# Re-staging of the quantise and third-layernorm software pipeline in the tail of the decoder layer (Vector, Scalar and GpSimd schedules)

A Trainium2 kernel in raw Bass, reviewed for correctness before it was run.

## The reference

~~~python
import numpy as np
import jax
import jax.numpy as jnp
def _softmax(x, axis=-1):
    return jax.nn.softmax(x, axis=axis)
def _gelu(x):
    return jax.nn.gelu(x, approximate=True)
def _silu(x):
    return jax.nn.silu(x)
def _sigmoid(x):
    return jax.nn.sigmoid(x)
def _layernorm(x, axis=-1, eps=1e-05):
    m = jnp.mean(x, axis=axis, keepdims=True)
    v = jnp.var(x, axis=axis, keepdims=True)
    return (x - m) / jnp.sqrt(v + eps)
def _scatter_add(tgt, idx, src, axis=0):
    return tgt.at[idx].add(src)
def _segment_sum(src, seg, n):
    return jax.ops.segment_sum(src, seg, n)
kernel_name = 'mk_decoder_preln_d1_seqx_r4_df1a2f'
def setup_inputs(seed: int=0):
    np.random.seed(seed)
    _w = jnp.asarray
    def _rec_inputs():
        import jax
        import jax.numpy as jnp
        _rk = jax.random.key(seed)
        x = -0.000125 + 0.9999 * jax.random.normal(jax.random.fold_in(_rk, 1), (2, 512, 1024), jnp.float32)
        _lenS = 512 - jax.random.randint(jax.random.fold_in(_rk, 7), (2,), 0, max(1, 512 // 4) + 1, jnp.int32)
        _lenS2 = 1024 - jax.random.randint(jax.random.fold_in(_rk, 8), (2,), 0, max(1, 1024 // 4) + 1, jnp.int32)
        _ctx_4096P = jax.random.normal(jax.random.fold_in(_rk, 11), (2, 16, 1024), jnp.float32)
        _ctx_4096c = jax.random.dirichlet(jax.random.fold_in(_rk, 511), 0.3 * jnp.ones((16,), jnp.float32), (2, 1024))
        _ctx_4096t = jnp.einsum('bsk,bkd->bsd', _ctx_4096c, _ctx_4096P)
        _ctx_4096t = _ctx_4096t * jax.lax.rsqrt(jnp.mean(jnp.square(_ctx_4096t)) + 1e-12) * 0.953939
        ctx_4096 = -5.72187e-05 + 0.999849 * (_ctx_4096t + 0.3 * jax.random.normal(jax.random.fold_in(_rk, 611), (2, 1024, 1024), jnp.float32))
        return (x, ctx_4096)
    x, ctx_4096 = _rec_inputs()
    def _L0_attn_setup():
        import jax, jax.numpy as jnp
        import numpy as np
        B, S, HID = (1, 512, 1024)
        H, HK, D = (32, 8, 128)
        L = D // 4
        key = jax.random.key(seed)
        ks = jax.random.split(key, 7)
        s = 0.02
        return {'hidden_states': jax.random.normal(ks[0], (B, S, HID), jnp.float32), 'Wq': jax.random.normal(ks[1], (H * D, HID), jnp.float32) * s, 'Wk_down': jax.random.normal(ks[2], (HK * L, HID), jnp.float32) * s, 'Wv_down': jax.random.normal(ks[3], (HK * L, HID), jnp.float32) * s, 'Wk_up': jax.random.normal(ks[4], (HK * D, HK * L), jnp.float32) * s, 'Wv_up': jax.random.normal(ks[5], (HK * D, HK * L), jnp.float32) * s, 'Wo': jax.random.normal(ks[6], (HID, H * D), jnp.float32) * s}
    _L0_attn_all = _L0_attn_setup()
    _L0_attn_in = {k: v for k, v in _L0_attn_all.items() if k in ('Wq', 'Wk_down', 'Wv_down', 'Wk_up', 'Wv_up', 'Wo')}
    del _L0_attn_all
    def _L0_xattn_setup():
        import jax, jax.numpy as jnp
        import numpy as np
        QMIN = 0.0
        QMAX = 255.0
        def fake_quant(x, scale, zp):
            s = scale.reshape(())
            z = zp.reshape(())
            q = jnp.clip(jnp.round(x / s + z), QMIN, QMAX)
            return (q - z) * s
        key = jax.random.key(seed)
        k1, k2 = jax.random.split(key)
        B, M, K, N = (4, 512, 1024, 1024)
        x1 = jax.random.normal(k1, (B, M, K), dtype=jnp.float32)
        x2 = jax.random.normal(k2, (B, K, N), dtype=jnp.float32)
        x1_scale = jnp.full((1,), 8.0 / 255.0, dtype=jnp.float32)
        x1_zp = jnp.full((1,), 128.0, dtype=jnp.float32)
        x2_scale = jnp.full((1,), 8.0 / 255.0, dtype=jnp.float32)
        x2_zp = jnp.full((1,), 128.0, dtype=jnp.float32)
        return {'x1': x1, 'x2': x2, 'x1_scale': x1_scale, 'x1_zp': x1_zp, 'x2_scale': x2_scale, 'x2_zp': x2_zp}
    _L0_xattn_all = _L0_xattn_setup()
    _L0_xattn_in = {k: v for k, v in _L0_xattn_all.items() if k in ('x1_scale', 'x1_zp', 'x2_scale', 'x2_zp')}
    del _L0_xattn_all
    def _L0_ffn_setup():
        import jax, jax.numpy as jnp
        import numpy as np
        IN_F = 1024
        OUT_F = 1024
        RANK = 8
        NUM_EXPERTS = 64
        TOP_K = 16
        ROUTER_DIM = 16
        ALPHA = 32
        SCALING = ALPHA / TOP_K
        BOTTLENECK = NUM_EXPERTS * RANK
        key = jax.random.key(seed)
        ks = jax.random.split(key, 5)
        x = jax.random.normal(ks[0], (4, 1024, IN_F), dtype=jnp.float32)
        bound_a = float(np.sqrt(6.0 / IN_F))
        A_w = jax.random.uniform(ks[1], (BOTTLENECK, IN_F), jnp.float32, -bound_a, bound_a)
        B_w = jax.random.normal(ks[2], (OUT_F, BOTTLENECK), dtype=jnp.float32) * 0.02
        Wq_w = jax.random.normal(ks[3], (ROUTER_DIM, IN_F), dtype=jnp.float32) * 0.02
        keys = jax.random.normal(ks[4], (NUM_EXPERTS, ROUTER_DIM), dtype=jnp.float32) * 0.01
        return {'x': x, 'A_w': A_w, 'B_w': B_w, 'Wq_w': Wq_w, 'keys': keys}
    _L0_ffn_all = _L0_ffn_setup()
    _L0_ffn_in = {k: v for k, v in _L0_ffn_all.items() if k in ('A_w', 'B_w', 'Wq_w', 'keys')}
    del _L0_ffn_all
    return {'x': x, 'ctx_4096': ctx_4096, 'L0_attn_Wq': _L0_attn_in['Wq'], 'L0_attn_Wk_down': _L0_attn_in['Wk_down'], 'L0_attn_Wv_down': _L0_attn_in['Wv_down'], 'L0_attn_Wk_up': _L0_attn_in['Wk_up'], 'L0_attn_Wv_up': _L0_attn_in['Wv_up'], 'L0_attn_Wo': _L0_attn_in['Wo'], 'L0_xattn_x1_scale': _L0_xattn_in['x1_scale'], 'L0_xattn_x1_zp': _L0_xattn_in['x1_zp'], 'L0_xattn_x2_scale': _L0_xattn_in['x2_scale'], 'L0_xattn_x2_zp': _L0_xattn_in['x2_zp'], 'L0_ffn_A_w': _L0_ffn_in['A_w'], 'L0_ffn_B_w': _L0_ffn_in['B_w'], 'L0_ffn_Wq_w': _L0_ffn_in['Wq_w'], 'L0_ffn_keys': _L0_ffn_in['keys']}
def reference(x, ctx_4096, L0_attn_Wq, L0_attn_Wk_down, L0_attn_Wv_down, L0_attn_Wk_up, L0_attn_Wv_up, L0_attn_Wo, L0_xattn_x1_scale, L0_xattn_x1_zp, L0_xattn_x2_scale, L0_xattn_x2_zp, L0_ffn_A_w, L0_ffn_B_w, L0_ffn_Wq_w, L0_ffn_keys):
    import jax
    import jax.numpy as jnp
    def _L0_attn_ref(hidden_states, Wq, Wk_down, Wv_down, Wk_up, Wv_up, Wo):
        import jax, jax.numpy as jnp
        import numpy as np
        B, S, HID = (1, 512, 1024)
        H, HK, D = (32, 8, 128)
        L = D // 4
        b, s, _ = hidden_states.shape
        q = (hidden_states @ Wq.T).reshape(b, s, H, D).transpose(0, 2, 1, 3)
        kc = (hidden_states @ Wk_down.T).reshape(b, s, HK, L).transpose(0, 2, 1, 3)
        vc = (hidden_states @ Wv_down.T).reshape(b, s, HK, L).transpose(0, 2, 1, 3)
        lat = jnp.concatenate([kc, vc], axis=-1).reshape(b, s, HK * 2 * L)
        k_cmp, v_cmp = jnp.split(lat, 2, axis=-1)
        k = (k_cmp @ Wk_up.T).reshape(b, s, HK, D).transpose(0, 2, 1, 3)
        v = (v_cmp @ Wv_up.T).reshape(b, s, HK, D).transpose(0, 2, 1, 3)
        n_rep = H // HK
        k = jnp.repeat(k, n_rep, axis=1)
        v = jnp.repeat(v, n_rep, axis=1)
        scale = 1.0 / jnp.sqrt(jnp.asarray(D, hidden_states.dtype))
        scores = jnp.einsum('bhqd,bhkd->bhqk', q, k) * scale
        causal = jnp.tril(jnp.ones((s, s), dtype=bool))
        scores = jnp.where(causal, scores, jnp.asarray(-1000000000.0, scores.dtype))
        attn = jax.nn.softmax(scores, axis=-1)
        out = jnp.einsum('bhqk,bhkd->bhqd', attn, v)
        out = out.transpose(0, 2, 1, 3).reshape(b, s, H * D)
        return out @ Wo.T
    def _L0_xattn_ref(x1, x2, x1_scale, x1_zp, x2_scale, x2_zp):
        import jax, jax.numpy as jnp
        import numpy as np
        QMIN = 0.0
        QMAX = 255.0
        def fake_quant(x, scale, zp):
            s = scale.reshape(())
            z = zp.reshape(())
            q = jnp.clip(jnp.round(x / s + z), QMIN, QMAX)
            return (q - z) * s
        q1 = fake_quant(x1, x1_scale, x1_zp)
        q2 = fake_quant(x2, x2_scale, x2_zp)
        return jnp.matmul(q1, q2)
    def _L0_ffn_ref(x, A_w, B_w, Wq_w, keys):
        import jax, jax.numpy as jnp
        import numpy as np
        IN_F = 1024
        OUT_F = 1024
        RANK = 8
        NUM_EXPERTS = 64
        TOP_K = 16
        ROUTER_DIM = 16
        ALPHA = 32
        SCALING = ALPHA / TOP_K
        BOTTLENECK = NUM_EXPERTS * RANK
        q = jnp.einsum('bsd,rd->bsr', x, Wq_w)
        scores = jnp.einsum('bsr,er->bse', q, keys)
        top_vals, top_idx = jax.lax.top_k(scores, TOP_K)
        top_w = jax.nn.softmax(top_vals, axis=-1)
        gate = jnp.sum(jax.nn.one_hot(top_idx, NUM_EXPERTS, dtype=top_w.dtype) * top_w[..., None], axis=-2)
        z = jnp.einsum('bsd,nd->bsn', x, A_w)
        z = z.reshape(*z.shape[:-1], NUM_EXPERTS, RANK)
        z_gated = (z * gate[..., None]).reshape(*z.shape[:-2], BOTTLENECK)
        out = jnp.einsum('bsn,on->bso', z_gated, B_w) * SCALING
        return out
    x = x + _L0_attn_ref(_layernorm(x, axis=-1), L0_attn_Wq, L0_attn_Wk_down, L0_attn_Wv_down, L0_attn_Wk_up, L0_attn_Wv_up, L0_attn_Wo)
    x = x + _L0_xattn_ref(_layernorm(x, axis=-1), ctx_4096, L0_xattn_x1_scale, L0_xattn_x1_zp, L0_xattn_x2_scale, L0_xattn_x2_zp)
    x = x + _L0_ffn_ref(_layernorm(x, axis=-1), L0_ffn_A_w, L0_ffn_B_w, L0_ffn_Wq_w, L0_ffn_keys)
    return x
_drawn_inputs = setup_inputs
def setup_inputs(seed=0):
    import zlib
    import numpy as np
    out = dict(_drawn_inputs(seed))
    spreads = {}
    factors = {'L0_attn_Wq': 7.002,
     'L0_attn_Wk_up': 6.804,
     'L0_ffn_A_w': 8.0,
     'L0_ffn_B_w': 8.0,
     'L0_ffn_Wq_w': 8.0,
     'L0_ffn_keys': 8.0}
    for name, (base, spread) in spreads.items():
        noise = np.random.default_rng([zlib.crc32(name.encode()), seed]).standard_normal(out[name].shape)
        drawn = base * np.exp(spread * noise) if base else spread * noise
        out[name] = jnp.asarray(drawn.astype(out[name].dtype))
    for name, factor in factors.items():
        out[name] = (out[name] * factor).astype(out[name].dtype)
    return out
~~~

## The kernel before

This version passed the check below.

Parts that the change does not touch are left out, as marked.

~~~python
from contextlib import ExitStack
import concourse.bass as bass
from concourse import mybir
ALU = mybir.AluOpType
ACT = mybir.ActivationFunctionType
F32 = mybir.dt.float32
F16 = mybir.dt.float16
BF16 = mybir.dt.bfloat16
P = 128
BATCH, SEQ, DIM = 2, 512, 1024
TOK = BATCH * SEQ
TT = TOK // P
KT = DIM // P
HEADS, KV_HEADS, HD = 32, 8, 128
GROUP = HEADS // KV_HEADS
LAT = HD // 4
QT = SEQ // P
HALF = 512
CTX_K, CTX_N = 1024, 1024
EXPERTS, RANK, TOP_K, ROUTER = 64, 8, 16, 16
BOTTLE = EXPERTS * RANK
BT = BOTTLE // P
EPS = 1e-5
S_H = 2.0 ** 8
S_W = 2.0 ** 8
S_LAT = 2.0 ** 6
S_K = 2.0 ** 4
S_V = 2.0 ** 6
S_Q = 2.0 ** 4
S_P = 2.0 ** 8
S_O = 2.0 ** 6
LAT_OUT = S_LAT / (S_H * S_W)
K_OUT = S_K / (S_LAT * S_W)
V_OUT = S_V / (S_LAT * S_W)
Q_OUT = S_Q / (S_H * S_W)
O_OUT = S_O / (S_P * S_V)
WO_OUT = 1.0 / (S_O * S_W)
SOFTMAX = HD ** -0.5 / (S_Q * S_K)
MASKED = -1.0e30
S_AT = {3: 0, 2: 4 * P, 0: 7 * P, 1: 8 * P}
S_BANKS = ((3,), (2, 0), (1,))
S_BLOCKS = 10
S_COLS = S_BLOCKS * P
O_AT = {q: (QT - 1 - q) * P for q in range(QT)}
PV_BANK = 5
WO_BANK = (6, 7)
DOWN_BANK = (4, 5, 6, 7)
PAIRS = TT // 2
S_Z = 2.0 ** 4
Z_OUT = S_Z / (S_H * S_W)
ROUTER_OUT = 1.0 / (S_H * S_W)
FFN_OUT = (32 / TOP_K) / (S_Z * S_W)
ROUND = 2.0 ** 23
CENTRE = 128.0
QMAX = 255.0
TAKEN = -3.0e38
CTX_CHUNKS = BATCH * CTX_K // P
TURN_BANK = 0
X_BANK = (1, 2)
H_BANK = (3, 4)
Z_BANK = 5
SMALL_BANK = 6
ZT_BANK = 7
COLUMN_BANK = (3, 4)
SECOND_X_BANK = (Z_BANK, ZT_BANK)
def x_banks(t):
    return SECOND_X_BANK if t == 1 else X_BANK
R_COL, S_COL = 0, P
STEPS_AHEAD = 2
ROUND_AHEAD = 3
UNITS = GROUP * BATCH
WO_CHUNKS = 2 * TT
WO_STEP = 4
LEAD = 2
LAG = 2
PAIR_UNITS = 4
DOWN = 4
H_BLOCK = {"B11": 0, "B21": 1, "B22": 2, "T4": 3, "T1": 4, "T2": 5, "T3": 6}
RIGHT = ("B11", "T2", "B21", "T3", "T1", "T4", "B22")
SUMS = ((1, 0, 1), (2, 0, 0), (3, 1, 2), (4, 2, 0), (4, 1, 1), (5, 2, 2), (6, 1, 1))
STEP_SUMS = ((0,), (1, 2), (3, 4, 5), (6,))
UNIT_ORDER = (0, 3, 2, 1)
UNIT_SUM = {0: 1, 3: 3, 2: 5, 1: 6}
STEP_UNITS = ((), (0,), (3, 2), (1,))
STEP_PRODUCTS = ((0, 1), (2, 3), (4, 5), (6,))
BLOCK_SLOT = (0, 1, 2, 3, 0, 1, 2)
A11, A12, A21, A22 = range(4)
Q_BANK = (4, 3)
CYCLES = 2 * KV_HEADS - 1
SUM_TMP = 3
T_ORDER = (("T1", 0, 3), ("T2", 1, 5), ("T4", 2, 7), ("T3", 3, 10))
T_OPS = 10
KV_ORDER = tuple(range(1, KV_HEADS)) + (0,)
KV_USES = (("k", 0), ("v", 0), ("k", 1), ("v", 1))
PLAIN_Q = 4
def kv_bank(v):
    return v % 8 if v < 28 else v - 28
def kv_before(v):
    return v + 1 if v < 28 else v + 5
def kv_done(v):
    return 2 * DOWN + v + 1 + (PLAIN_Q if v >= 28 else 0)
def q_slot(half, unit):
    return (unit, (0, 3, 2, 1)[unit])[half]
# ... lines 104 to 113 left out
LAST_WO = wo_number(KV_HEADS - 1, UNITS, 0) - 1
# ... lines 115 to 121 left out
SIDE = 3
B_PIECES = 2 * BT
def decoder_layer(nc, x, ctx_in, wq, wdown, wup, wo, a_w, b_w, router_w, keys, quant, ctx_whole, b_whole, kv_whole, out):
    ctx = ExitStack()
    def sb(name, shape, dt):
        return ctx.enter_context(nc.sbuf_tensor(name, shape, dt))
    def sem(name):
        return ctx.enter_context(nc.semaphore(name))
    with ctx:
        ps = ctx.enter_context(nc.psum_tensor("ps", [P, 8, HALF], F32))
        x_sb = sb("x_sb", [P, TT, DIM], F32)
        h_b = sb("h_b", [P, len(H_BLOCK), 2, KT // 2, SEQ], F16)
        k_t = sb("k_t", [P, 2, TOK], F16)
        v_sb = sb("v_sb", [P, 2, BATCH, QT, HD], F16)
        wq_in = sb("wq_in", [P, 4, HALF], F32)
        wq_sb = sb("wq_sb", [P, 4, 2, HALF], F16)
        q_tmp = sb("q_tmp", [P, 4, SEQ], F32)
        wo_in = sb("wo_in", [P, 2, DIM], F32)
# ... lines 140 to 150 left out
        row_inv = sb("row_inv", [P, 2, QT], F32)
        stats = sb("stats", [P, 3 * TT, 2, 6], F32)
        mean_var = sb("mean_var", [P, 3 * TT, 2], F32)
        var_eps = sb("var_eps", [P, 3 * TT], F32)
# ... lines 155 to 158 left out
        minus_half = sb("minus_half", [P, 1], F32)
        b_out = sb("b_out", [P, 2, HALF], F16)
        side_in = sb("side_in", [P, CTX_N], F32)
        side_out = sb("side_out", [P, 2, CTX_N], BF16)
# ... lines 163 to 166 left out
        inv_scale = sb("inv_scale", [P, 2], F32)
        both_scales = sb("both_scales", [P, 1], F32)
        shift = sb("shift", [P, 2], F32)
        shift_scaled = sb("shift_scaled", [P, 3], F32)
# ... lines 171 to 321 left out
        def _(sp):
            sp.dma_start(x_sb[:, 0, :], x[0]).then_inc(x_loaded[0], 16)
            for n in range(DOWN):
                sp.dma_start(x_sb[:, n + 1, :], x[n + 1]).then_inc(x_loaded[n + 1], 16)
                sp.dma_start(down_in[:, n, :], wdown[n]).then_inc(down_loaded[n], 16)
            for t in range(DOWN + 1, TT):
                sp.dma_start(x_sb[:, t, :], x[t]).then_inc(x_loaded[t], 16)
            for n in range(3):
                sp.dma_start(up_in[:, n, :], wup[KV_ORDER[n]]).then_inc(up_loaded[n], 16)
# ... lines 331 to 334 left out
            def load_wq(place, head):
                half = place % 2
                sp.dma_start(wq_in[:, place, :], wq[head][:, half * HALF:(half + 1) * HALF]).then_inc(wq_loaded[place], 16)
            for place in range(4):
                load_wq(place, place // 2)
# ... lines 340 to 475 left out
            for t in range(TT):
                sp.wait_ge(out_done, 2 * t + 2)
                sp.dma_start(out[t], x_sb[:, t, :]).then_inc(stored, 16)
            sp.wait_ge(stored, 16 * TT)
        @block.gpsimd
        def _(pool):
# ... lines 482 to 495 left out
            def part_sums(n):
# ... lines 497 to 499 left out
                def lo(block):
                    return block[:, 1, n, :]
                chain = ((0, hi(b12), ALU.subtract, hi(b11)), (0, None, ALU.add, lo(b12)), (0, None, ALU.subtract, lo(b11)),
                         (1, hi(b22), ALU.subtract, q_tmp[:, 0, :]), (1, None, ALU.add, lo(b22)),
                         (2, hi(b21), ALU.subtract, q_tmp[:, 1, :]), (2, None, ALU.add, lo(b21)),
                         (3, hi(b22), ALU.subtract, hi(b12)), (3, None, ALU.add, lo(b22)), (3, None, ALU.subtract, lo(b12)))
                for i, (place, left_, op, right) in enumerate(chain):
                    done = T_OPS * n + i
# ... lines 508 to 511 left out
                    at = q_tmp[:, place, :]
                    nc.gpsimd.tensor_tensor(at, at if left_ is None else left_, right, op).then_inc(t_op, 1)
            pool.wait_ge(ht_lo, 2 * TT)
            for n in range(KT // 2):
                part_sums(n)
            def wq_sum_1(m):
# ... lines 518 to 522 left out
                pool.sem_inc(pool_passed)
                nc.gpsimd.tensor_tensor(q_tmp[:, SUM_TMP, :], wq_in[:, A21, :], wq_in[:, A22, :], ALU.add)\
                    .then_inc(wq_summed, 1)
                pool.wait_ge(wq_summed, 4 * m + 1)
# ... lines 527 to 553 left out
            def add_chunk(g, n, b):
                pool.wait_ge(side_read, SIDE * g + 2 * n + 1)
                pool.sem_inc(pool_passed)
                at = ctx_sum[:, b, :]
                nc.gpsimd.tensor_tensor(at, at, side_out[:, n, :], ALU.add).then_inc(ctx_summed, 1)
                pool.wait_ge(ctx_summed, 2 * g + n + 2)
                pool.sem_inc(pool_passed)
            def group(g, b):
                last = kind_of(g) == "last"
                for u in range(UNITS):
                    m = 2 * g + u // PAIR_UNITS
                    pool.wait_ge(inv_done, UNITS * g + u + 1)
                    pool.sem_inc(pool_passed)
                    for q in range(QT):
                        at = prob[:, u % 2, S_AT[q]:S_AT[q] + (q + 1) * P]
                        ins = nc.gpsimd.tensor_scalar(at, at, row_inv[:, u % 2, q:q + 1], S_P, ALU.mult, ALU.mult)
                    ins.then_inc(prob_normed, 1)
                    if u % PAIR_UNITS == 0 and not (last and u >= PAIR_UNITS):
                        wq_sum_4(m)
                    if u % PAIR_UNITS == 2 and not last:
                        wq_sum_1(m + 1)
                    if u % PAIR_UNITS == 3 and not last:
                        wq_sum_2(m + 1)
                    if u == 1:
                        clip(2 * g)
                    if u == 3:
                        add_chunk(g, 0, b)
                    if u == 6:
                        clip(2 * g + 1)
                    if u == 7:
                        add_chunk(g, 1, b)
            with pool.Fori(0, KV_HEADS // 2) as g:
                group(g, 0)
            with pool.Fori(KV_HEADS // 2, KV_HEADS - 1) as g:
                group(g, 1)
            group(KV_HEADS - 1, 1)
            n = TT
            for i in range(-ROUND_AHEAD, TT):
                for t, k in ((i, 2), (i + ROUND_AHEAD, 1)):
                    if 0 <= t < TT:
                        n += 1
                        pool.wait_ge(var_done, n)
                        nc.gpsimd.tensor_tensor(rstd0[:, k * TT + t:k * TT + t + 1], var_eps[:, k * TT + t:k * TT + t + 1],
                                                minus_half[:, :], ALU.pow).then_inc(pow_done, 1)
        @block.scalar
        def _(act):
            def split_hi(dst, src, signal, scale):
                nc.scalar.activation(dst, src, ACT.Copy, scale=scale).then_inc(signal, 1)
            def block_split(i, place, slot):
                split_hi(wq_sb[:, slot, 0, :], place, wq_hi, S_W)
            def block(i, g, u, step):
                m = 2 * g + u // PAIR_UNITS
                behind = None if i < 2 or not (kind_of(g) == "first" and u < PAIR_UNITS) else True
                if i == 2:
                    act.wait_ge(wq_loaded[A12], 16 * m + 32)
                    if behind:
                        act.wait_ge(gen_done, 2 * DOWN + 28 + PLAIN_Q)
                    else:
                        act.wait_ge(prod_done, 7 * m)
                    place = wq_in[:, A12, :]
                if i == 3:
                    act.wait_ge(wq_summed, 4 * m + 2)
                    if not behind:
                        act.wait_ge(prod_done, 7 * m - 3)
                    place = wq_in[:, A21, :]
                if i == 4:
# ... lines 620 to 639 left out
            def wo_split(g, n):
# ... lines 641 to 644 left out
                elif n < 2:
                    act.wait_ge(wo_done, wo_number(g, 1, 3))
                else:
                    act.wait_ge(wo_done, wo_number(g, 5, 3))
                split_hi(wo_sb[:, n, 0, :], wo_in[:, n % 2, :], wo_hi, S_W)
# ... lines 650 to 665 left out
            def ln1_apply(t):
                if t >= 2:
                    act.wait_ge(ln_turned, 2 * (t - 1))
                act.wait_ge(rstd_done, t + 1)
                nc.scalar.activation(hn[:, t % 2, :], x_sb[:, t, :], ACT.Identity, bias=ln_bias[:, t:t + 1],
                                     scale=rstd1[:, 2, t:t + 1]).then_inc(ln_done, 1)
            def down_hi(n):
# ... lines 673 to 750 left out
            def copy_p1(g, u):
                m = 2 * g + u // PAIR_UNITS
                act.wait_ge(prod_done, 7 * m + 1)
                if not (kind_of(g) == "first" and u < PAIR_UNITS):
                    act.wait_ge(q_lo, 4 * m + 2)
                else:
                    act.wait_ge(t_lo, 16)
                split_hi(q_tmp[:, 0, :], ps[:, Q_BANK[0], :], p1_copied, Q_OUT)
# ... lines 759 to 827 left out
                group(g)
            group(KV_HEADS - 1)
            p_split(KV_HEADS - 1, UNITS - 1)
            wo_split(KV_HEADS - 1, 3)
            for n in range(UNITS - LAG, UNITS):
                o_split(KV_HEADS - 1, n)
            def scale_rows(t):
                act.wait_ge(ln2_done, t + 1)
                if t >= 2:
                    act.wait_ge(x_rounded, t - 1)
                nc.scalar.activation(hn[:, t % 2, :], x_sb[:, t, :], ACT.Identity, bias=x_bias[:, t:t + 1],
                                     scale=x_scale[:, 1, t:t + 1]).then_inc(x_affine, 1)
            def sum_rows(t):
                act.wait_ge(x_rounded, t + 1)
                nc.scalar.activation(side_out[:, t % 2, :], x_q[:, t % 2, :], ACT.Identity, scale=shift_scaled[:, 1:2],
                                     accum_out=row_term[:, t:t + 1]).then_inc(row_summed, 1)
            act.wait_ge(ctx_stored, 16 * CTX_CHUNKS)
            act.wait_ge(ctx_summed, CTX_CHUNKS + 1)
            for t in range(STEPS_AHEAD):
                scale_rows(t)
            def copy_turned(t):
                act.wait_ge(x_turned, t + 1)
                nc.scalar.activation(x_qt[:, t % 2, :], ps[:, TURN_BANK, :].bitcast(BF16), ACT.Copy).then_inc(x_qt_copied, 1)
            copy_turned(0)
            sum_rows(0)
            copy_turned(1)
            sum_rows(1)
            scale_rows(2)
            for i in range(0, TT + STEPS_AHEAD):
                if 0 <= i - 1 < TT:
                    t = i - 1
                    act.wait_ge(r_done, t + 1)
                    nc.scalar.activation(r_q[:, t % 2, :], ps[0:2 * ROUTER, SMALL_BANK, R_COL:R_COL + P], ACT.Copy,
                                         scale=ROUTER_OUT).then_inc(r_copied, 1)
                if 0 <= i < TT:
                    act.wait_ge(rstd3_done, i + 1)
                    if i >= 2:
                        act.wait_ge(h3_turned, 2 * (i - 1))
                    nc.scalar.activation(h3[i % 2], x_sb[:, i, :], ACT.Identity, bias=h3_bias[:, i:i + 1],
                                         scale=rstd1[:, 2, 2 * TT + i:2 * TT + i + 1]).then_inc(h3_done, 1)
                if 1 <= i and i + 1 < TT:
                    copy_turned(i + 1)
                if 0 <= i - 1 < TT:
                    t = i - 1
                    act.wait_ge(s_done, t + 1)
                    nc.scalar.activation(score[:, t % 2, :], ps[:, SMALL_BANK, S_COL:S_COL + EXPERTS], ACT.Copy)\
                        .then_inc(s_copied, 1)
                    act.wait_ge(best_done, t + 1)
                    nc.scalar.activation(weight[:, t % 2, :], score[:, t % 2, :], ACT.Exp, bias=neg_best[:, t % 2:t % 2 + 1])\
                        .then_inc(weighted, 1)
                if 1 <= i and i + 1 < TT:
                    sum_rows(i + 1)
                if i + ROUND_AHEAD < TT:
                    scale_rows(i + ROUND_AHEAD)
                if 0 <= i < TT:
                    for j in range(2):
                        act.wait_ge(h3_turned, 2 * i + j + 1)
                        if j == 0 and i >= 2:
                            act.wait_ge(z_done, i - 1)
                        split_hi(h3_t[:, i % 2, 0, j * HALF:(j + 1) * HALF], ps[:, H_BANK[j], :], h3_hi, S_H)
                if 0 <= i - 1 < TT:
                    t = i - 1
                    act.wait_ge(z_turned, t + 1)
                    split_hi(z_t[:, t % 2, 0, :], ps[:, ZT_BANK, :], zt_hi, 1.0)
        @block.vector
        def _(dve):
            newtons = [0]
            def link(ins):
                newtons[0] += 1
                ins.then_inc(newton, 1)
                dve.wait_ge(newton, newtons[0])
            def split_lo(dst, src, hi, signal, scale):
                nc.vector.scalar_tensor_tensor(dst, src, scale, hi, ALU.mult, ALU.subtract).then_inc(signal, 1)
            variances = [0]
            def ln_stats(k, t):
                n = k * TT + t
                for j in range(2):
                    ins = nc.vector.bn_stats(stats[:, n, j, :], x_sb[:, t, j * HALF:(j + 1) * HALF])
                link(ins)
                return ln_variance(n)
            def ln_variance(n):
                link(nc.vector.bn_aggr(mean_var[:, n, :], stats[:, n, :, :].rearrange("p a b -> p (a b)")))
                nc.vector.tensor_scalar(var_eps[:, n:n + 1], mean_var[:, n, 1:2], EPS, None, ALU.add).then_inc(var_done, 1)
                variances[0] += 1
                return variances[0]
            def ln_rstd(k, t, turn):
                n = k * TT + t
                dve.wait_ge(pow_done, turn)
                link(nc.vector.tensor_tensor(rstd1[:, 0, n:n + 1], rstd0[:, n:n + 1], rstd0[:, n:n + 1], ALU.mult))
                link(nc.vector.tensor_scalar(rstd1[:, 1, n:n + 1], rstd1[:, 0, n:n + 1], var_eps[:, n:n + 1], -0.5,
                                             ALU.mult, ALU.mult))
                return nc.vector.scalar_tensor_tensor(rstd1[:, 2, n:n + 1], rstd1[:, 1, n:n + 1], 1.5, rstd0[:, n:n + 1],
                                                      ALU.add, ALU.mult)
            def ln1_rstd(t, turn):
                link(ln_rstd(0, t, turn))
                nc.vector.scalar_tensor_tensor(ln_bias[:, t:t + 1], mean_var[:, t, 0:1], -1.0, rstd1[:, 2, t:t + 1],
                                               ALU.mult, ALU.mult).then_inc(rstd_done, 1)
            def ln1_stats(t):
                dve.wait_ge(x_loaded[t], 16)
# ... lines 927 to 935 left out
            def latent_lo(b, hp):
                dve.wait_ge(gen_hi, b * DOWN + hp + 1)
                for half in range(2):
                    for j in range(2):
                        src, (hi, lo) = latent_views(b, hp, half, j)
                        ins = nc.vector.scalar_tensor_tensor(lo, src, LAT_OUT, hi, ALU.mult, ALU.subtract)
                ins.then_inc(gen_read, 1)
            def down_lo(n):
# ... lines 944 to 975 left out
            dve.wait_ge(quant_loaded, 16)
            link(nc.vector.reciprocal(inv_scale[:, 0:1], quant_sb[:, 0:1]))
            link(nc.vector.reciprocal(inv_scale[:, 1:2], quant_sb[:, 2:3]))
            link(nc.vector.tensor_tensor(both_scales[:, :], quant_sb[:, 0:1], quant_sb[:, 2:3], ALU.mult))
            for n in range(2):
                link(nc.vector.tensor_scalar(shift[:, n:n + 1], quant_sb[:, 2 * n + 1:2 * n + 2], -1.0, CENTRE,
                                             ALU.mult, ALU.add))
            for n in range(2):
                link(nc.vector.tensor_scalar(shift_scaled[:, n:n + 1], shift[:, n:n + 1], both_scales[:, :], None, ALU.mult))
            link(nc.vector.tensor_scalar(shift_scaled[:, 2:3], shift_scaled[:, 0:1], shift[:, 1:2], float(CTX_K),
                                         ALU.mult, ALU.mult))
# ... lines 987 to 1026 left out
            def combine(g, u, n):
# ... lines 1028 to 1039 left out
                nc.vector.scalar_tensor_tensor(q_tmp[:, dst, :], ps[:, Q_BANK[product % 2], :], Q_OUT, q_tmp[:, src, :],
                                               ALU.mult, ALU.add).then_inc(combined, 1)
            def q_part(g, u, unit):
                half = u // PAIR_UNITS
# ... lines 1044 to 1053 left out
            def wo_add(number, bank, c):
                dve.wait_ge(wo_done, number)
                t, half = c // 2, c % 2
                at = x_sb[:, t, half * HALF:(half + 1) * HALF]
                nc.vector.scalar_tensor_tensor(at, ps[:, bank, :], WO_OUT, at, ALU.mult, ALU.add).then_inc(wo_read, 1)
            def step_add(g, u, i):
                chunks = wo_span(kind_of(g) == "first", u)[2]
                if len(chunks):
                    wo_add(wo_number(g, u, i), WO_BANK[i % 2], chunks[i])
            def maxima(g, u):
# ... lines 1064 to 1077 left out
                nc.vector.tensor_scalar(neg_max[:, u % 2, :], row_max[:, u % 2, :], -SOFTMAX, None,
                                        ALU.mult).then_inc(scores_read, 1)
            def p_split(g, n):
                dve.wait_ge(p_hi, UNITS * g + n + 1)
# ... lines 1082 to 1134 left out
            def column_add(b):
                for j in range(2):
                    dve.wait_ge(column_done, 2 * b + j + 1)
                    nc.vector.tensor_scalar(column_term[:, b, j * HALF:(j + 1) * HALF], ps[:, COLUMN_BANK[j], :],
                                            shift_scaled[:, 0:1], shift_scaled[:, 2:3], ALU.mult, ALU.add)\
                        .then_inc(column_read, 1)
            def last_outputs():
# ... lines 1142 to 1155 left out
                for c in range(WO_CHUNKS):
                    number = LAST_WO + 2 * WO_STEP + c + 1
                    wo_add(number, PAIR1_BANK[c % 8], c)
                    for t in range(STEPS_AHEAD):
                        if c == 2 * t + 1:
                            dve.wait_ge(wo_read, number)
                            turns[t] = quantise_start(t)
                        if c == 4 + 3 * t:
                            quantise_apply(t, turns[t])
                        if c == 6 + 3 * t:
                            quantise_end(t)
            def a_split(n):
                dve.wait_ge(wq_hi, 7 * (CYCLES - 1) + 11 + n + 1)
                split_lo(a_sb[:, 1, n, :], wq_in[:, 2 * (n % 2):2 * (n % 2) + 2, :].rearrange("p a b -> p (a b)"),
                         a_sb[:, 0, n, :], wq_lo, S_W)
            def b_split(g):
                dve.wait_ge(side_hi, g + 1)
                split_lo(b_out[:, 1, :], side_in[:, 0:HALF], b_out[:, 0, :], side_read, S_W)
            def ctx_round(g, n):
                if kind_of(g) != "first":
# ... lines 1176 to 1178 left out
                nc.vector.tensor_scalar(side_out[:, n, :], side_in[:, :], ROUND, -(ROUND + CENTRE),
                                        ALU.add, ALU.add).then_inc(side_read, 1)
            def quantise_start(t):
                turn = ln_stats(1, t)
                return turn
            def quantise_apply(t, turn):
                n = TT + t
                link(ln_rstd(1, t, turn))
                link(nc.vector.scalar_tensor_tensor(x_scale[:, 0, t:t + 1], rstd1[:, 2, n:n + 1], -1.0, inv_scale[:, 0:1],
                                                    ALU.mult, ALU.mult))
                nc.vector.tensor_tensor(x_scale[:, 1, t:t + 1], rstd1[:, 2, n:n + 1], inv_scale[:, 0:1], ALU.mult)
                nc.vector.scalar_tensor_tensor(x_bias[:, t:t + 1], mean_var[:, n, 0:1], x_scale[:, 0, t:t + 1],
                                               quant_sb[:, 1:2], ALU.mult, ALU.add).then_inc(ln2_done, 1)
            def quantise_end(t):
                at = hn[:, t % 2, :]
                dve.wait_ge(x_affine, t + 1)
                link(nc.vector.tensor_scalar(at, at, QMAX, 0.0, ALU.min, ALU.max))
                if t >= 2:
                    dve.wait_ge(x_turned, t - 1)
                    dve.wait_ge(row_summed, t - 1)
                nc.vector.tensor_scalar(x_q[:, t % 2, :], at, ROUND, -(ROUND + CENTRE), ALU.add, ALU.add)\
                    .then_inc(x_rounded, 1)
            group(0)
            with dve.Fori(1, KV_HEADS - 1) as g:
                group(g)
            group(KV_HEADS - 1)
            last_outputs()
            def fold(t):
                b = t // QT
                dve.wait_ge(x_affine, t + 1)
                dve.wait_ge(row_summed, t + 1)
                dve.wait_ge(column_read, 4)
                nc.vector.scalar_tensor_tensor(x_sb[:, t, :], column_term[:, b, :], row_term[:, t:t + 1], x_sb[:, t, :],
                                               ALU.add, ALU.add).then_inc(x_folded, 1)
            def out_add(t, j):
                at = slice(j * HALF, (j + 1) * HALF)
                dve.wait_ge(out_full, 2 * t + j + 1)
                nc.vector.scalar_tensor_tensor(x_sb[:, t, at], ps[:, X_BANK[j], :], gate_scale[:, t:t + 1],
                                               x_sb[:, t, at], ALU.mult, ALU.add).then_inc(out_done, 1)
            def x_add(t):
                dve.wait_ge(x_folded, t + 1)
                n = 2 * TT + t
                for j in range(2):
                    at = slice(j * HALF, (j + 1) * HALF)
                    dve.wait_ge(x_done, 2 * t + j + 1)
                    nc.vector.scalar_tensor_tensor(x_sb[:, t, at], ps[:, x_banks(t)[j], :], both_scales[:, :],
                                                   x_sb[:, t, at], ALU.mult, ALU.add).then_inc(x_added, 1)
                    dve.wait_ge(x_added, 2 * t + j + 1)
                    ins = nc.vector.bn_stats(stats[:, n, j, :], x_sb[:, t, at])
                link(ins)
                return ln_variance(n)
            def bias3(t, turn):
                n = 2 * TT + t
                link(ln_rstd(2, t, turn))
                nc.vector.scalar_tensor_tensor(h3_bias[:, t:t + 1], mean_var[:, n, 0:1], -1.0, rstd1[:, 2, n:n + 1],
                                               ALU.mult, ALU.mult).then_inc(rstd3_done, 1)
            def h3_split(t):
                for j in range(2):
                    at = slice(j * HALF, (j + 1) * HALF)
                    dve.wait_ge(h3_hi, 2 * t + j + 1)
                    split_lo(h3_t[:, t % 2, 1, at], ps[:, H_BANK[j], :], h3_t[:, t % 2, 0, at], h3_lo, S_H)
            def z_split(t):
                dve.wait_ge(zt_hi, t + 1)
                split_lo(z_t[:, t % 2, 1, :], ps[:, ZT_BANK, :], z_t[:, t % 2, 0, :], zt_lo, 1.0)
            fold(0)
            fold(1)
            quantise_apply(2, quantise_start(2))
            quantise_end(2)
            for i in range(TT + STEPS_AHEAD):
                if i < TT:
                    turn3 = x_add(i)
                if i == 0:
                    bias3(i, turn3)
                if i + ROUND_AHEAD < TT:
                    turn2 = quantise_start(i + ROUND_AHEAD)
                if 0 < i < TT:
                    bias3(i, turn3)
                if i + ROUND_AHEAD < TT:
                    quantise_apply(i + ROUND_AHEAD, turn2)
                if 0 <= i - 1 < TT:
                    t = i - 1
                    dve.wait_ge(s_copied, t + 1)
                    link(nc.vector.max(best[:, t % 2, 0, :], score[:, t % 2, :]))
                    nc.vector.tensor_scalar(neg_best[:, t % 2:t % 2 + 1], best[:, t % 2, 0, 0:1], -1.0, None, ALU.mult)\
                        .then_inc(best_done, 1)
                    link(nc.vector.match_replace(left[:, t % 2, 0, :], best[:, t % 2, 0, :], score[:, t % 2, :], TAKEN))
                    link(nc.vector.max(best[:, t % 2, 1, :], left[:, t % 2, 0, :]))
                    link(nc.vector.match_replace(left[:, t % 2, 1, :], best[:, t % 2, 1, :], left[:, t % 2, 0, :], TAKEN))
                    dve.wait_ge(weighted, t + 1)
                    link(nc.vector.scalar_tensor_tensor(gate[:, t % 2, :], left[:, t % 2, 1, :], TAKEN, weight[:, t % 2, :],
                                                        ALU.is_equal, ALU.mult, accum_out=gate_sum[:, t:t + 1]))
                    dve.wait_ge(z_done, t + 1)
                    if t >= 1:
                        dve.wait_ge(z_turned, t)
                    nc.vector.scalar_tensor_tensor(
                        gated.rearrange("p (e r) -> p e r", r=RANK),
                        ps[:, Z_BANK, :].rearrange("p (e r) -> p e r", r=RANK), Z_OUT,
                        gate[:, t % 2, :].unsqueeze(2).to_broadcast([P, EXPERTS, RANK]), ALU.mult, ALU.mult)\
                        .then_inc(z_gated, 1)
                    link(nc.vector.reciprocal(gate_inv[:, t:t + 1], gate_sum[:, t:t + 1]))
                    link(nc.vector.tensor_scalar(gate_scale[:, t:t + 1], gate_inv[:, t:t + 1], FFN_OUT, None, ALU.mult))
                if 0 <= i - 2 < TT:
                    out_add(i - 2, 0)
                if i == 0:
                    h3_split(i)
                if i + ROUND_AHEAD < TT:
                    quantise_end(i + ROUND_AHEAD)
                if 0 < i < TT:
                    h3_split(i)
                if i == TT:
                    z_split(i - 1)
                if 0 <= i - 2 < TT:
                    out_add(i - 2, 1)
                if 0 <= i - 1 < TT - 1:
                    z_split(i - 1)
                if 1 <= i and i + 1 < TT:
                    fold(i + 1)
        @block.tensor
        def _(pe):
            PASSES = ((0, 0), (0, 1), (1, 0))
            def split_product(out_, pairs, start=True, stop=True):
                n = 0
                for lhs, rhs in pairs:
                    for i, j in PASSES:
                        ins = nc.tensor.matmul(out_, lhs(i), rhs(j), start=start and n == 0,
                                               stop=stop and n == 3 * len(pairs) - 1)
                        n += 1
                return ins
            pe.wait_ge(consts, 6)
            def columns(t):
                pe.wait_ge(ln_done, t + 1)
                for j in range(2):
                    if t >= 2:
                        pe.wait_ge(ht_lo, 2 * (t - 2) + j + 1)
                    for k in range(4):
# ... lines 1314 to 1351 left out
            def kv_products(n):
                pe.wait_ge(up_lo, n + 1)
                for i, (kind, b) in enumerate(KV_USES):
                    v = 4 * n + i
                    pe.wait_ge(gen_read, max(kv_before(v), 2 * DOWN if b == 1 else DOWN))
                    (k_product if kind == "k" else v_product)(n, b, kv_bank(v)).then_inc(gen_done, 1)
            pe.wait_ge(ht_lo, 2 * TT)
            for n in range(KV_HEADS - 1):
# ... lines 1360 to 1368 left out
            def query_product(g, u, i):
# ... lines 1370 to 1378 left out
                elif i == 2:
                    pe.wait_ge(p1_copied, m + 1)
                else:
                    pe.wait_ge(combined, 7 * m + (0, 0, 0, 1, 2, 3, 5)[i])
                split_product(ps[:, Q_BANK[i % 2], :],
# ... lines 1384 to 1426 left out
            def scores(g, u):
# ... lines 1428 to 1435 left out
                else:
                    pe.wait_ge(q_lo, 4 * (2 * g + half) + (1 if unit == 0 else 4))
                if not (isinstance(g, int) and g == 0 and u == 0):
                    pe.wait_ge(scores_read, UNITS * g + u)
# ... lines 1440 to 1491 left out
            def turn_x(t):
# ... lines 1493 to 1497 left out
                if t >= 2:
                    pe.wait_ge(x_done, 2 * (t - 1))
                for k in range(KT):
                    ins = nc.tensor.transpose(ps[:, TURN_BANK, :].bitcast(BF16)[:, k * P:(k + 1) * P],
                                              x_q[:, t % 2, k * P:(k + 1) * P], ident_b[:, :])
                ins.then_inc(x_turned, 1)
            def x_product(t):
                b = t // QT
                pe.wait_ge(x_qt_copied, t + 1)
                if t < 2:
                    pe.wait_ge(wo_read, max(last_reader(bank) for bank in x_banks(t)))
                if t % QT == 0:
                    pe.wait_ge(ctx_loaded[b], 16)
                for j in range(2):
                    if t >= 3:
                        pe.wait_ge(out_done, 2 * (t - 3) + j + 1)
                    if t == 2:
                        pe.wait_ge(x_added, j + 1)
                    for k in range(KT):
                        ins = nc.tensor.matmul(ps[:, x_banks(t)[j], :], x_qt[:, t % 2, k * P:(k + 1) * P],
                                               ctx_q[:, b, k, j * HALF:(j + 1) * HALF], start=k == 0, stop=k == KT - 1)
                    ins.then_inc(x_done, 1)
            for i in range(WO_STEP):
                pair0_chunk(i)
# ... lines 1522 to 1549 left out
            for i in range(TT + STEPS_AHEAD):
                if 2 <= i < TT:
                    x_product(i)
                if 0 <= i - 1 < TT:
# ... lines 1554 to 1567 left out
                    if t == 0:
                        pe.wait_ge(x_added, 4)
                    if t >= 1:
                        pe.wait_ge(z_gated, t)
# ... lines 1572 to 1582 left out
                if 0 <= i - 2 < TT:
                    t = i - 2
                    pe.wait_ge(zt_lo, t + 1)
                    if t == 0:
                        for part in range(2):
                            pe.wait_ge(b_loaded[part], 16)
                    pe.wait_ge(x_added, 2 * min(i + 1, TT))
                    out_product(t, 0)
                if 0 <= i < TT:
# ... lines 1592 to 1623 left out
def kernel(**inputs):
# ... lines 1625 to 1633 left out
    aps = {k: nc.dram_tensor("in_" + k, v.shape, mybir.dt.from_np(v.dtype), kind="ExternalInput").ap()
           for k, v in arrays.items()}
    ctx_whole = nc.dram_tensor("ctx_quantised", (CTX_CHUNKS, P, CTX_N), BF16, kind="Internal").ap()
    b_whole = nc.dram_tensor("b_parts", (B_PIECES, P, 2 * HALF), F16, kind="Internal").ap()
    kv_whole = nc.dram_tensor("kv_parts", (KV_HEADS, P, 4 * TOK), F16, kind="Internal").ap()
    out = nc.dram_tensor("out", (TT, P, DIM), F32, kind="ExternalOutput").ap()
# ... lines 1640 to 1644 left out
~~~

## The change

The tail interleaves rounding of the cross-attention input with the third layernorm and the expert FFN. This version drops the rounding lead from three token tiles to two. It splits `x_add` into `x_half` and `x_end`, and unrolls the first tiles on the Vector engine so that `bias3(0)` is issued before `fold(1)` and tile 2's quantisation, which starts the FFN of tile 0 sooner. GpSimd's `pow` order and ScalarE's `scale_rows` calls are renumbered to match.

~~~diff
--- before.py
+++ after.py
@@ -66,9 +66,8 @@
 def x_banks(t):
     return SECOND_X_BANK if t == 1 else X_BANK
 R_COL, S_COL = 0, P
 STEPS_AHEAD = 2
-ROUND_AHEAD = 3
 UNITS = GROUP * BATCH
 WO_CHUNKS = 2 * TT
 WO_STEP = 4
 LEAD = 2
@@ -587,10 +586,10 @@
             with pool.Fori(KV_HEADS // 2, KV_HEADS - 1) as g:
                 group(g, 1)
             group(KV_HEADS - 1, 1)
             n = TT
-            for i in range(-ROUND_AHEAD, TT):
-                for t, k in ((i, 2), (i + ROUND_AHEAD, 1)):
+            for i in range(-STEPS_AHEAD, TT):
+                for t, k in (((0, 2), (1, 2), (2, 1)) if i == 0 else ((3, 1),) if i == 1 else ((i, 2), (i + STEPS_AHEAD, 1))):
                     if 0 <= t < TT:
                         n += 1
                         pool.wait_ge(var_done, n)
                         nc.gpsimd.tensor_tensor(rstd0[:, k * TT + t:k * TT + t + 1], var_eps[:, k * TT + t:k * TT + t + 1],
@@ -851,9 +850,8 @@
             copy_turned(0)
             sum_rows(0)
             copy_turned(1)
             sum_rows(1)
-            scale_rows(2)
             for i in range(0, TT + STEPS_AHEAD):
                 if 0 <= i - 1 < TT:
                     t = i - 1
                     act.wait_ge(r_done, t + 1)
@@ -876,10 +874,10 @@
                     nc.scalar.activation(weight[:, t % 2, :], score[:, t % 2, :], ACT.Exp, bias=neg_best[:, t % 2:t % 2 + 1])\
                         .then_inc(weighted, 1)
                 if 1 <= i and i + 1 < TT:
                     sum_rows(i + 1)
-                if i + ROUND_AHEAD < TT:
-                    scale_rows(i + ROUND_AHEAD)
+                if 0 <= i < TT - STEPS_AHEAD:
+                    scale_rows(i + STEPS_AHEAD)
                 if 0 <= i < TT:
                     for j in range(2):
                         act.wait_ge(h3_turned, 2 * i + j + 1)
                         if j == 0 and i >= 2:
@@ -1214,20 +1212,19 @@
                 at = slice(j * HALF, (j + 1) * HALF)
                 dve.wait_ge(out_full, 2 * t + j + 1)
                 nc.vector.scalar_tensor_tensor(x_sb[:, t, at], ps[:, X_BANK[j], :], gate_scale[:, t:t + 1],
                                                x_sb[:, t, at], ALU.mult, ALU.add).then_inc(out_done, 1)
-            def x_add(t):
+            def x_half(t, j):
+                at = slice(j * HALF, (j + 1) * HALF)
                 dve.wait_ge(x_folded, t + 1)
-                n = 2 * TT + t
-                for j in range(2):
-                    at = slice(j * HALF, (j + 1) * HALF)
-                    dve.wait_ge(x_done, 2 * t + j + 1)
-                    nc.vector.scalar_tensor_tensor(x_sb[:, t, at], ps[:, x_banks(t)[j], :], both_scales[:, :],
-                                                   x_sb[:, t, at], ALU.mult, ALU.add).then_inc(x_added, 1)
-                    dve.wait_ge(x_added, 2 * t + j + 1)
-                    ins = nc.vector.bn_stats(stats[:, n, j, :], x_sb[:, t, at])
-                link(ins)
-                return ln_variance(n)
+                dve.wait_ge(x_done, 2 * t + j + 1)
+                nc.vector.scalar_tensor_tensor(x_sb[:, t, at], ps[:, x_banks(t)[j], :], both_scales[:, :],
+                                               x_sb[:, t, at], ALU.mult, ALU.add).then_inc(x_added, 1)
+                dve.wait_ge(x_added, 2 * t + j + 1)
+                return nc.vector.bn_stats(stats[:, 2 * TT + t, j, :], x_sb[:, t, at])
+            def x_end(t):
+                link(x_half(t, 1))
+                return ln_variance(2 * TT + t)
             def bias3(t, turn):
                 n = 2 * TT + t
                 link(ln_rstd(2, t, turn))
                 nc.vector.scalar_tensor_tensor(h3_bias[:, t:t + 1], mean_var[:, n, 0:1], -1.0, rstd1[:, 2, n:n + 1],
@@ -1240,22 +1237,28 @@
             def z_split(t):
                 dve.wait_ge(zt_hi, t + 1)
                 split_lo(z_t[:, t % 2, 1, :], ps[:, ZT_BANK, :], z_t[:, t % 2, 0, :], zt_lo, 1.0)
             fold(0)
+            x_half(0, 0)
+            bias3(0, x_end(0))
             fold(1)
-            quantise_apply(2, quantise_start(2))
+            x_half(1, 0)
+            h3_split(0)
+            turn3 = x_end(1)
+            turn2 = quantise_start(2)
+            quantise_apply(2, turn2)
+            bias3(1, turn3)
             quantise_end(2)
-            for i in range(TT + STEPS_AHEAD):
-                if i < TT:
-                    turn3 = x_add(i)
-                if i == 0:
+            for i in range(1, TT + STEPS_AHEAD):
+                if 1 < i < TT:
+                    x_half(i, 0)
+                    turn3 = x_end(i)
+                if i + STEPS_AHEAD < TT:
+                    turn2 = quantise_start(i + STEPS_AHEAD)
+                if 1 < i < TT:
                     bias3(i, turn3)
-                if i + ROUND_AHEAD < TT:
-                    turn2 = quantise_start(i + ROUND_AHEAD)
-                if 0 < i < TT:
-                    bias3(i, turn3)
-                if i + ROUND_AHEAD < TT:
-                    quantise_apply(i + ROUND_AHEAD, turn2)
+                if i + STEPS_AHEAD < TT:
+                    quantise_apply(i + STEPS_AHEAD, turn2)
                 if 0 <= i - 1 < TT:
                     t = i - 1
                     dve.wait_ge(s_copied, t + 1)
                     link(nc.vector.max(best[:, t % 2, 0, :], score[:, t % 2, :]))
@@ -1278,13 +1281,11 @@
                     link(nc.vector.reciprocal(gate_inv[:, t:t + 1], gate_sum[:, t:t + 1]))
                     link(nc.vector.tensor_scalar(gate_scale[:, t:t + 1], gate_inv[:, t:t + 1], FFN_OUT, None, ALU.mult))
                 if 0 <= i - 2 < TT:
                     out_add(i - 2, 0)
-                if i == 0:
-                    h3_split(i)
-                if i + ROUND_AHEAD < TT:
-                    quantise_end(i + ROUND_AHEAD)
-                if 0 < i < TT:
+                if i + STEPS_AHEAD < TT:
+                    quantise_end(i + STEPS_AHEAD)
+                if i < TT:
                     h3_split(i)
                 if i == TT:
                     z_split(i - 1)
                 if 0 <= i - 2 < TT:
~~~

## The check

The check is the build for the chip, then a run in the instruction-level simulator with its race detector on. The run must end, and the outputs must be finite and agree with the reference within bounds. The ways it can end:

A. it passes
B. a data race: two accesses to the same memory (SBUF, PSUM or DRAM) that nothing orders, a PSUM bank conflict among them
C. a semaphore race: a wait that different increments can meet, or an increment or clear that is not ordered with a wait and can change what the wait sees
D. deadlock or hang: instructions wait on each other for ever, whether the build finds the cycle, the simulator stops, or the run times out
E. NaN or inf turns up in an output or on the way
F. wrong values: finite, but they differ from the reference by more than the check allows
G. a read of memory that was never written or still holds another tile's data, or an access out of bounds
H. the build refuses the kernel: no space, an operand or instruction that the hardware rules do not allow, or a check of the builder such as low-precision accumulation
I. the chip stops the program with an error

## The review, before the run

The change only reorders three in-order instruction streams, so the main risk is a cyclic wait. After that come the `var_done`/`pow_done` numbering and the reuse of `hn`, `x_q`, `h3_t` and the PSUM banks.

**Vector against Scalar at the pipeline start (least trusted).** After `last_outputs()`, the Vector order is:
- `fold(0)`, `x_half(0, 0)`, `bias3(0, x_end(0))`, `fold(1)`, `x_half(1, 0)`
- `h3_split(0)`
- `x_end(1)`, `quantise_start(2)`, `quantise_apply(2, turn2)`, `bias3(1, turn3)`, `quantise_end(2)`

`h3_split(0)` executes `dve.wait_ge(h3_hi, 2 * t + j + 1)`, so it needs `h3_hi` at 1 and then 2. In the code shown, `h3_hi` is raised only by ScalarE's `split_hi(h3_t[:, i % 2, 0, ...], ..., h3_hi, S_H)`, at the end of loop trip i = 0.

ScalarE trip i = 0 runs as follows:
- It waits for `rstd3_done` 1, which `bias3(0)` supplies, and writes `h3[0]`.
- `copy_turned` and `sum_rows` are skipped because they need `1 <= i`.
- `if 0 <= i < TT - STEPS_AHEAD: scale_rows(i + STEPS_AHEAD)` then calls `scale_rows(2)`. Its first line is `act.wait_ge(ln2_done, t + 1)`, which needs 3.
- The two `h3_hi` splits come only after that.

`ln2_done` is raised once per `quantise_apply`. `last_outputs` applies tiles 0 and 1 (`for t in range(STEPS_AHEAD)`), which leaves it at 2. The third increment is `quantise_apply(2, turn2)`, which stands after `h3_split(0)` in the Vector stream.

So Vector holds at `h3_hi >= 1` with the value 0, and ScalarE holds at `ln2_done >= 3` with the value 2. Each needed increment lies behind the other engine's blocked wait. Both streams are in order, and neither GpSimd nor TensorE raises either semaphore in the code shown. TensorE and GpSimd then starve too; GpSimd waits at `var_done` 12.

The old code avoided this. `quantise_apply(2, quantise_start(2))` ran before the Vector loop, and ScalarE ran `scale_rows(2)` before its own loop. At i = 0 the old `scale_rows(3)` needed `quantise_apply(3)`, which preceded `h3_split(0)`. In the new code the steady trips are sound: for i ≥ 1, `quantise_apply(i + 2)` precedes `h3_split(i)`. Only the unrolled start inverts the order.

**`var_done` and `pow_done`: safe.** Vector produces turn 11 = (k2, t0), 12 = (k2, t1), 13 = (k1, t2), 14 = (k1, t3), 15 = (k2, t2), 16 = (k1, t4). GpSimd's tuples at i = 0, 1, 2 give the same sequence.

**`x_added`: safe.** The `x_half` calls run (0,0), (0,1), (1,0), (1,1), (2,0) and so on, so `2 * t + j + 1` is met in order.

**`bn_stats` half 0: safe.** It stays unlinked, as before, and the linked half 1 follows it on the same engine.

**`x_sb` order: safe.** `quantise_start(t)` reads tile t one trip before `fold(t)` rewrites it. `fold` waits for `x_affine` t+1, so ScalarE has read the tile.

**`hn` and `x_q` reuse: safe.** `scale_rows(t)` waits for `x_rounded` t-1. `quantise_end(t)` waits for `x_turned` and `row_summed` t-1.

**PSUM: nothing new visible before the stop.** `x_half(1, 0)` reads bank 5 after `x_done` 3. TensorE's first reuse of that bank waits for `x_added` 4.

**Loop coverage: safe.** The Vector loop starts at 1, and every old trip-0 action appears in the unrolled part. `ROUND_AHEAD` has no remaining use in the shown code.

**Numerics, shapes and dtypes: unchanged.** The same operations run on the same operands.

The cycle uses only semaphore values visible here, and it is reached on every run. No earlier race or bad read is apparent.

A 2%, B 1%, C 1%, D 94%, E 0%, F 1%, G 0.5%, H 0.5%, I 0%.

Forecast: D.

## The result

The version deadlocked.

~~~text
DeadlockException: Deadlock detected!
simulate(): machine quiescent with 19 timeline(s) still parked — deadlock:
  core 0 I-1221: parked on SemWait { wait: SyncWait { sync_type: semaphore, id: 140, ant_name: Some("var_done"), wait_mode: sem_ge_imm, wait_value: Some(12), wait_reg: None }, receive_overhead_ns: 35 }
  core 0 I-1223: parked on DeviceAcquire { device: Engine { engine: Pool, component: WAIT_STAGE }, role: OTHER, parts: DeviceParts { mask: 65535, mode: 0 } }
  core 0 I-1225: parked on DeviceAcquire { device: Engine { engine: Pool, component: WAIT_STAGE }, role: OTHER, parts: DeviceParts { mask: 65535, mode: 0 } }
  core 0 I-1227: parked on DeviceAcquire { device: Engine { engine: Pool, component: WAIT_STAGE }, role: OTHER, parts: DeviceParts { mask: 65535, mode: 0 } }
  core 0 I-1229: parked on DeviceAcquire { device: Engine { engine: Pool, component: WAIT_STAGE }, role: OTHER, parts: DeviceParts { mask: 65535, mode: 0 } }
  core 0 I-1231: parked on DeviceAcquire { device: Engine { engine: Pool, component: WAIT_STAGE }, role: OTHER, parts: DeviceParts { mask: 65535, mode: 0 } }
  core 0 I-1233: parked on DeviceAcquire { device: Engine { engine: Pool, component: WAIT_STAGE }, role: OTHER, parts: DeviceParts { mask: 65535, mode: 0 } }
  core 0 I-1235: parked on DeviceAcquire { device: Engine { engine: Pool, component: WAIT_STAGE }, role: OTHER, parts: DeviceParts { mask: 65535, mode: 0 } }
  core 0 I-1237: parked on DeviceAcquire { device: Engine { engine: Pool, component: WAIT_STAGE }, role: OTHER, parts: DeviceParts { mask: 65535, mode: 0 } }
  core 0 I-1245: parked on DeviceAcquire { device: Engine { engine: Pool, component: ISSUE_QUEUE }, role: OTHER, parts: DeviceParts { mask: 65535, mode: 0 } }
  core 0 I-2166: parked on SemWait { wait: SyncWait { sync_type: semaphore, id: 181, ant_name: Some("ln2_done"), wait_mode: sem_ge_imm, wait_value: Some(3), wait_reg: None }, receive_overhead_ns: 4 }
  core 0 I-3957: parked on SemWait { wait: SyncWait { sync_type: semaphore, id: 174, ant_name: Some("h3_hi"), wait_mode: sem_ge_imm, wait_value: Some(1), wait_reg: None }, receive_overhead_ns: 7 }
  core 0 I-3959: parked on DeviceAcquire { device: Engine { engine: DVE, component: WAIT_STAGE }, role: OTHER, parts: DeviceParts { mask: 65535, mode: 0 } }
  core 0 I-3961: parked on DeviceAcquire { device: Engine { engine: DVE, component: WAIT_STAGE }, role: OTHER, parts: DeviceParts { mask: 65535, mode: 0 } }
  core 0 I-607: parked on SemWait { wait: SyncWait { sync_type: semaphore, id
~~~

## The repair

A later version passed the same check. Against the failing version:

~~~diff
--- before.py
+++ after.py
@@ -869,26 +869,28 @@
                     t = i - 1
                     act.wait_ge(s_done, t + 1)
                     nc.scalar.activation(score[:, t % 2, :], ps[:, SMALL_BANK, S_COL:S_COL + EXPERTS], ACT.Copy)\
                         .then_inc(s_copied, 1)
                     act.wait_ge(best_done, t + 1)
                     nc.scalar.activation(weight[:, t % 2, :], score[:, t % 2, :], ACT.Exp, bias=neg_best[:, t % 2:t % 2 + 1])\
                         .then_inc(weighted, 1)
                 if 1 <= i and i + 1 < TT:
                     sum_rows(i + 1)
-                if 0 <= i < TT - STEPS_AHEAD:
+                if 1 <= i < TT - STEPS_AHEAD:
                     scale_rows(i + STEPS_AHEAD)
                 if 0 <= i < TT:
                     for j in range(2):
                         act.wait_ge(h3_turned, 2 * i + j + 1)
                         if j == 0 and i >= 2:
                             act.wait_ge(z_done, i - 1)
                         split_hi(h3_t[:, i % 2, 0, j * HALF:(j + 1) * HALF], ps[:, H_BANK[j], :], h3_hi, S_H)
+                if i == 0:
+                    scale_rows(STEPS_AHEAD)
                 if 0 <= i - 1 < TT:
                     t = i - 1
                     act.wait_ge(z_turned, t + 1)
                     split_hi(z_t[:, t % 2, 0, :], ps[:, ZT_BANK, :], zt_hi, 1.0)
         @block.vector
         def _(dve):
             newtons = [0]
             def link(ins):
                 newtons[0] += 1
~~~

## Which parts matter

Each of these was run through the same check:

- only the part of the repair at lines 878 to 878 (from `if 0 <= i < TT - STEPS_AHEAD:`) of the failing version: deadlocked, as before
- only the part of the repair at lines 886 to 886 (from `if 0 <= i - 1 < TT:`) of the failing version: deadlocked, as before

## Why

**What the tool shows.** Three waits head the queues: `ln2_done` for 3, `h3_hi` for 1, and `var_done` for 12 on Pool. The printed list breaks off inside one more semaphore wait, that of I-607, before its semaphore is named, so where TensorE stood is not shown.

**Code order on the Vector engine.** `last_outputs()` applies tiles 0 and 1, so `ln2_done` stands at 2. Then come `fold(0)`, `x_half(0, 0)`, `bias3(0, x_end(0))`, `fold(1)`, `x_half(1, 0)` and `h3_split(0)`. Only after these come `x_end(1)`, `quantise_start(2)` and `quantise_apply(2, turn2)`. Only the last of these raises `ln2_done` to 3.

**Code order on ScalarE.** Trip i = 0 writes `h3[0]`. It then reaches `scale_rows(i + STEPS_AHEAD)`, which is `scale_rows(2)` and begins with `act.wait_ge(ln2_done, t + 1)`, a wait for 3. The two `split_hi(..., h3_hi, S_H)` calls, which raise `h3_hi`, stand after it.

**The cycle.** Vector waits in `h3_split(0)` for `h3_hi` 1, whose increment lies behind ScalarE's blocked `scale_rows(2)`. ScalarE waits there for `ln2_done` 3, whose increment lies behind Vector's blocked `h3_split(0)`.

**Pool is a follower.** Its counter starts at 8. Tiles 0 and 1 of the second layernorm take 9 and 10, `x_end(0)` gives 11, and 12 must come from `x_end(1)`, which stands after `h3_split(0)`.

**Which edit did it.** Before the change, `quantise_apply(2, quantise_start(2))` ran before the Vector loop. In trip 0, `quantise_apply(3)` ran before `h3_split(0)`. Placing `h3_split(0)` ahead of `quantise_apply(2)` inverts this. Moving `scale_rows(2)` from before ScalarE's loop into trip 0 is not late enough to match. By the code, leaving it before the loop would also have hung, since the `h3_hi` splits would still follow it (not run).

**The repair.** It moves `scale_rows(2)` behind the trip-0 splits and changes nothing else in the lines shown. Two edits do this: `if 1 <= i < TT - STEPS_AHEAD:` removes the early call, and `if i == 0: scale_rows(STEPS_AHEAD)` adds it after the splits. ScalarE now raises `h3_hi` first, Vector runs on to `quantise_apply(2)`, `ln2_done` becomes 3, and `scale_rows(2)` can go. `quantise_end(2)` then gets its `x_affine` 3. This is a cure: no wait was weakened, and the version passed.

**The parts.**
- The line 886 edit alone keeps the early call, so the first cycle stands untouched.
- The line 878 edit alone removes `scale_rows(2)` altogether. By the code, Vector would then stop in `quantise_end(2)` at `x_affine` 3. ScalarE would get no further in trip 1 than its wait for `best_done` 1, which Vector raises only in its loop, after that same `quantise_end(2)`; the next `scale_rows` call stands behind that wait.

The runs of both parts report a deadlock, but their waiters are not printed. The second cycle is therefore read from the code. Both edits are needed.

**Left unchanged.** The passing version keeps the Pool tuple order, the `x_half`/`x_end` split and the Vector order. The Vector order is one half of the cycle, but it needs no edit once ScalarE's order fits it.

## On a chip

It would hang on a chip as well: the code makes each engine wait for an increment that the other issues only later in its own stream. The Trainium skill's PSUM page calls the ScalarE and VectorE queues strict FIFO, and its page on debugging hangs names an unsatisfiable set of semaphore waits as a cause of kernel hangs. No chip run is shown.

## The review in hindsight

The review was right in both letter and mechanism. The deciding step was to write out the Vector start and ScalarE's trip 0 side by side, with the value of each semaphore. "Vector holds at `h3_hi >= 1` with the value 0, and ScalarE holds at `ln2_done >= 3` with the value 2" matches the two wait values in the tool text.

Its side remark that GpSimd waits at `var_done` 12 also matches, and it came from counting the turns rather than from guessing. The claim that the steady trips are sound for i ≥ 1 agrees with the repair, which leaves the order of those trips alone. One remark is loose: the old trip 0 also quantised tile 3, which now stands in trip 1 of the loop and not in the unrolled part. No action is lost by that.

## What to carry to other kernels

When a software pipeline is re-staged across engines that run in order, write each engine's prologue and first trip in code order. For every wait, note the value reached so far and where the next increment stands in the other stream. A steady state that is sound says nothing about a peeled start: hoisting one consumer there can pass the producer that its partner still needs. When a call is moved, check both the removal and the new place, since here either edit alone still deadlocked.
